# A change to a kernel

A Trainium2 kernel in raw Bass. Each change is traced through the code before it is run; then its result is given, and at the end why.

## The inputs

The reference program's inputs, by name, type and shape:

~~~text
dense_ctx: float32 [1024, 16]
ids: int32 [1024, 39]
tbl_0: float32 [1250, 16]
tbl_1: float32 [12500, 16]
tbl_2: float32 [125000, 16]
tbl_3: float32 [1000, 16]
tbl_4: float32 [125000, 16]
tbl_5: float32 [1250, 16]
tbl_6: float32 [125000, 16]
tbl_7: float32 [1250, 16]
tbl_8: float32 [125000, 16]
tbl_9: float32 [1000, 16]
tbl_10: float32 [125000, 16]
tbl_11: float32 [1250, 16]
tbl_12: float32 [125000, 16]
tbl_13: float32 [125000, 16]
tbl_14: float32 [1250, 16]
tbl_15: float32 [1250, 16]
tbl_16: float32 [125000, 16]
tbl_17: float32 [1000, 16]
tbl_18: float32 [125000, 16]
tbl_19: float32 [1000, 16]
tbl_20: float32 [12500, 16]
tbl_21: float32 [1000, 16]
tbl_22: float32 [1000, 16]
tbl_23: float32 [125000, 16]
tbl_24: float32 [1250, 16]
tbl_25: float32 [125000, 16]
tbl_26: float32 [125000, 16]
tbl_27: float32 [12500, 16]
tbl_28: float32 [1250, 16]
tbl_29: float32 [1000, 16]
tbl_30: float32 [1250, 16]
tbl_31: float32 [125000, 16]
tbl_32: float32 [125000, 16]
tbl_33: float32 [1250, 16]
tbl_34: float32 [1250, 16]
tbl_35: float32 [1000, 16]
tbl_36: float32 [12500, 16]
tbl_37: float32 [12500, 16]
tbl_38: float32 [1250, 16]
W_top1: float32 [208, 512]
b_top1: float32 [512]
W_top2: float32 [512, 256]
b_top2: float32 [256]
W_top3: float32 [256, 1]
L0_rec_W0: float32 [1521, 128]
L0_rec_W1: float32 [2496, 128]
~~~

## The kernel

This version passes the check below. Lines that stand in the diff are not repeated here, as marked.

~~~python
from contextlib import ExitStack
import numpy as np
import concourse.bass as bass
from concourse import mybir
ALU = mybir.AluOpType
ACT = mybir.ActivationFunctionType
AX = mybir.AxisListType
F32 = mybir.dt.float32
F32R = mybir.dt.float32r
BF16 = mybir.dt.bfloat16
I32 = mybir.dt.int32
P = 128
BATCH, FIELDS, DIM, MAPS = 1024, 39, 16, 128
NEXT = MAPS // 2
DENSE, TOP1, TOP2 = 16, 512, 256
BLOCKS = BATCH // P
QUARTERS = 4
TILES = BLOCKS * QUARTERS
DT = DIM // QUARTERS
BANK = 512
COLS = DT * P
PAIR = 2
WIDE = PAIR * COLS
SHIFTS = FIELDS // 2 + 1
REP = 3
ROWS0 = REP * FIELDS
CH0 = -(-SHIFTS // REP)
CH1 = -(-FIELDS // 2)
PARTS = 3
# ... lines 30 to 65 stand in the diff
    for s in range(SHIFTS):
        for f in range(FIELDS):
            g = (f + s) % FIELDS
            a[s % REP * FIELDS + f, s // REP] = f * FIELDS + g
            if s:
                b[s % REP * FIELDS + f, s // REP] = g * FIELDS + f
    return a, b
def selections():
    sel = np.zeros((PARTS, FIELDS, SELS, P), np.float32)
    for s in range(SHIFTS):
        for f in range(FIELDS):
            for g in (f, (f + s) % FIELDS):
                sel[:, g, s // REP, s % REP * FIELDS + f] = 1
    for f in range(FIELDS):
        sel[:, f, CH0 + f // 2, f % 2 * NEXT:f % 2 * NEXT + NEXT] = 1
    return sel.reshape(PARTS * FIELDS, SELS, P)
def own_squares():
    fold = np.zeros((ROWS0, CH0, FIELDS), np.float32)
    for s in range(SHIFTS):
        for f in range(FIELDS):
            for g in {f, (f + s) % FIELDS}:
                fold[s % REP * FIELDS + f, s // REP, g] = -1 if s else 2
    return fold
def build(nc, ids, tables, sel_in, fold_in, w0a_in, w0b_in, w1_in, dense_in, top1_in, b1_in, top2_in, b2_in,
          top3_in, eye_in, out):
# ... lines 91 to 124 stand in the diff
        def sem(name):
# ... lines 126 to 131 stand in the diff
        hid = sb("hid", [P, RING, COLS])
        maps = sb("maps", [P, 2, QUARTERS, COLS])
        squares = sb("squares", [P, NSQ, WIDE])
        products = sb("products", [P, NKEPT, WIDE])
        zh = sb("zh", [P, NBUF, WIDE], F32R)
        zl = sb("zl", [P, NBUF, WIDE], F32R)
        wh = sb("wh", [P, SELS, MAPS], F32R)
        wl = sb("wl", [P, SELS, MAPS], F32R)
# ... lines 140 to 160 stand in the diff
        ids_loaded = sem("ids_loaded")
        w_loaded = sem("w_loaded")
        sel_loaded = sem("sel_loaded")
        top_loaded = sem("top_loaded")
# ... lines 165 to 170 stand in the diff
        filled = sem("filled")
        copied = sem("copied")
        squared = sem("squared")
        multiplied = sem("multiplied")
        rounded = sem("rounded")
        low_v = sem("low_v")
        low_p = sem("low_p")
        summed = sem("summed")
        hid_ready = sem("hid_ready")
        direct_ready = sem("direct_ready")
# ... lines 181 to 230 stand in the diff
            def gather(f):
                pool.indirect_dma_start(rows[:, f * DIM:(f + 1) * DIM], None, tables[f],
                                        bass.IndirectOffsetOnAxis(ap=ids_now[:, f:f + 1], axis=0)).then_inc(gathered, 16)
            def gather_share(tables_, n, of):
                k = len(tables_)
                for f in tables_[k * n // of:k * (n + 1) // of]:
                    gather(f)
            def slots_of(e, i):
                if e < 0:
                    return
                b, at = place_of(e)
                start = GATHER_FIRST if e >= head else per_block - head
                if at == start and b + 2 < BLOCKS:
                    pool.wait_ge(ids_loaded, 16 * (b + 3) + i * 16)
                    pool.wait_ge(split, 4 * (b + 1) + 2 + i * 4)
                s = e - LOW_LAG
                if kind_of(s) == "0":
                    pool.wait_ge(squared, through("steps0", s, i))
# ... lines 249 to 255 stand in the diff
                if at >= start and b + 2 < BLOCKS:
                    gather_share(range(FIRST_TABLES), at - start, per_block - start)
                if at < GATHER_REST and 0 <= b < BLOCKS - 1:
                    gather_share(range(FIRST_TABLES, FIELDS), at, GATHER_REST)
            pool.wait_ge(ids_loaded, 16)
            for f in range(FIELDS):
                gather(f)
            timeline(pool, slots_of)
        @block.vector
        def _(dve):
            rows_df = rows[:].rearrange("p (f d) -> p d f", d=DIM)
            def split_rows(n, b, i):
                if n == 0:
# ... lines 269 to 274 stand in the diff
                if n == 1:
                    ins = dve.tensor_tensor(rest[:], rows_df, parts[:, :, 0, :], ALU.subtract)
                if n == 2:
                    ins = dve.tensor_copy(parts[:, :, 1, :], rest[:])
                if n == 3:
# ... lines 280 to 312 stand in the diff
                for c in range(BLOCKS):
                    if last["0", QUARTERS * c + QUARTERS - 1] + SUM_LAG == e:
# ... lines 315 to 320 stand in the diff
            w1h = wh[:, CH0:SELS, :].rearrange("p c m -> p (c m)")
            w1l = wl[:, CH0:SELS, :].rearrange("p c m -> p (c m)")
            dve.wait_ge(w_loaded, 64)
            dve.tensor_tensor(stage_w0a, stage_w0a, stage_w0b, ALU.add).then_inc(setup_v, 1)
# ... lines 325 to 332 stand in the diff
            dve.tensor_copy(w0h, stage_w0a)
            dve.tensor_copy(w1h, stage_w1).then_inc(setup_v, 1)
            dve.wait_ge(setup_v, 5)
            dve.tensor_tensor(w0l, stage_w0a, w0h.bitcast(F32), ALU.subtract)
            dve.tensor_tensor(w1l, stage_w1, w1h.bitcast(F32), ALU.subtract).then_inc(w_ready, 1)
# ... lines 338 to 368 stand in the diff
                act.wait_ge(summed, through("steps", last["0", tile], i))
                act.activation(hid[0:NEXT, tile % RING, :], a[0:NEXT], ACT.Relu)
                act.activation(hid[NEXT:P, tile % RING, :], a[0:NEXT], ACT.Relu).then_inc(hid_ready, 1)
                if tile >= QUARTERS and tile % QUARTERS == 0:
                    act.wait_ge(direct_feats, tile // QUARTERS + i)
                act.activation(maps[NEXT:P, 0, tile % QUARTERS, :], a[NEXT:P], ACT.Relu).then_inc(direct_ready, 1)
            def relu1(tile, i):
                act.wait_ge(summed, through("steps", last["1", tile], i))
# ... lines 377 to 385 stand in the diff
                    copy_out(e, i)
                for tile in range(TILES):
                    if last["0", tile] + RELU_LAG == e:
                        relu0(tile, i)
# ... lines 390 to 434 stand in the diff
            def product(e, i, low):
# ... lines 436 to 448 stand in the diff
                    ins.then_inc(summed, 1)
                    return
                if c == 0 and kind == "0" and tile == 2:
# ... lines 452 to 458 stand in the diff
                else:
                    pe.wait_ge(rounded, through("steps1", e, i))
                for n in chunks:
                    for w_ in (wh, wl):
# ... lines 463 to 473 stand in the diff
                ins = pe.matmul(acc[0][0:FIELDS, 0:MAPS], fold[:, c, :], stage_w0a[:, c * MAPS:(c + 1) * MAPS],
                                start=(c == 0), stop=(c == CH0 - 1))
# ... lines 476 to 504 stand in the diff
    nc = bacc.Bacc("TRN2", target_bir_lowering=False, num_devices=1)
    arrays = {}
    def given(name, a):
        a = np.ascontiguousarray(a)
        arrays[name] = a
        return nc.dram_tensor(name, a.shape, mybir.dt.from_np(a.dtype), kind="ExternalInput").ap()
    def rows_of(w, index):
        w = np.concatenate([w, np.zeros((1, w.shape[1]), w.dtype)])
        return w[index].reshape(index.shape[0], -1)
    w0 = np.asarray(inputs["L0_rec_W0"])
    w1 = np.asarray(inputs["L0_rec_W1"])
    a, b = pairs()
    w1_at = np.arange(CH1)[None, :] * P + np.arange(P)[:, None]
    w1_at[w1_at >= FIELDS * NEXT] = -1
    t1 = np.asarray(inputs["W_top1"])
    top1 = np.zeros((P, 2, TOP1), t1.dtype)
    top1[:, 0] = t1[NEXT:NEXT + MAPS]
    top1[NEXT:, 1] = t1[0:NEXT]
    top1[0:DENSE, 1] = t1[NEXT + MAPS:]
    args = [
        given("ids_dram", np.asarray(inputs["ids"]).reshape(BLOCKS, P, FIELDS)),
        [given(f"tbl_{f}_dram", np.asarray(inputs[f"tbl_{f}"])) for f in range(FIELDS)],
        given("sel_dram", selections().reshape(PARTS * FIELDS, SELS * P)),
        given("fold_dram", own_squares()),
# ... lines 529 to 535 stand in the diff
        given("b2_dram", np.asarray(inputs["b_top2"]).reshape(-1, P).T),
        given("top3_dram", np.asarray(inputs["W_top3"]).reshape(-1, P).T),
        given("eye_dram", np.eye(P, dtype=np.float32)),
        nc.dram_tensor("y_dram", (1, BATCH), F32, kind="ExternalOutput").ap(),
    ]
    build(nc, *args)
    r = run_bass_kernel_spmd(nc, [arrays], core_ids=[0])
    return r.results[0]["y_dram"].reshape(BATCH, 1)
~~~

## The check

Each version is built for the chip and then run in the instruction-level simulator with its race detector on. The run must end, and the outputs must be finite and agree with the reference within bounds. A version can fail by a data race, a semaphore race, a deadlock, NaN or inf, wrong values, a read of memory that it has not written, or a refusal by the build. The simulator fills memory that was never written with NaN and refuses most reads of bytes that still belong to an earlier tile. The race detector takes semaphore waits and drains, with what follows from them, as order. Queue order serves between TensorE's matmuls and transposes, except in the row-tile case below; on another engine it does not order a compute instruction's write after an earlier compute instruction's read, whatever the distance. It also counts as data races, when nothing orders them, two engines on one PSUM bank and 32-partition quadrant, reads included; two matmuls from different row tiles of one tiling mode into one bank and quadrant; and two Pool instructions in which different Q7 cores both read or both write the same 16 partitions, the cores being counted from each operand's start partition. A wait on an engine's compute instruction covers its earlier compute instructions. Most reads of SBUF or PSUM bytes last written under another tensor's name are refused, padding included.

## Change 1, to the kernel above

~~~diff
--- before.py
+++ after.py
@@ -30,36 +30,52 @@
 SELS = CH0 + CH1
 STEPS0 = -(-CH0 // PAIR)
 STEPS1 = CH1 // PAIR
-TILE_EVENTS = "110" * STEPS0 + "1T1"
-AHEAD = {"1": 0, "0": 2, "T": 3}
-POOL_LOW = (0,)
+BLOCK_EVENTS = ("1D0110110110DT1", "1D01101M10110DT1", "1D01N10110110DT1", "1D0110110110DT1")
+AHEAD = {"1": 0, "P": 0, "D": 0, "0": 2, "T": 3}
+LAYER1 = "1PD"
+TOWER = "MNY"
 RING = 4
 LOOK = 3
 PE_LOW_LAG = 1
 HEAD_EVENTS = [("T", 0), ("T", 1)] + [("0", 0)] * STEPS0 + [("0", 1)] * STEPS0 + [("T", 2)] + [("-", None)] * 4
+TAIL_EVENTS = [("-", None)] * 6 + [(k, BLOCKS - 1) for k in TOWER]
 SLOTS = 3
 NBUF = 7
 NSQ = 4
-NKEPT = 2
+NKEPT = 4
+STORE_LAG = 2
+LEAD = 4
 LOW_LAG = 1
 RELU_LAG = 3
 SUM_LAG = RELU_LAG + 2
-GATHER_FIRST, FIRST_TABLES = 21, 29
+GATHER_FIRST, FIRST_TABLES = 21, 30
 GATHER_REST = 13
 SPLIT_AT = 16
 def plan():
     events, done = [], {}
-    def add(kind, tile):
-        if tile is None or tile < TILES:
-            n = done.get((kind, tile), 0)
-            done[kind, tile] = n + 1
-            events.append((kind, tile, PAIR * n))
+    def add(kind, at):
+        if kind in AHEAD and at >= TILES:
+            return
+        if kind in TOWER and at < 0:
+            kind = "-"
+        layer = "1" if kind in LAYER1 else kind
+        n = done.get((layer, at), 0)
+        done[layer, at] = n + 1
+        events.append((kind, at, PAIR * n))
     for kind, tile in HEAD_EVENTS:
         add(kind, tile)
     for t in range(TILES):
-        for kind in TILE_EVENTS:
-            add(kind, t + AHEAD[kind])
+        for kind in BLOCK_EVENTS[t % QUARTERS]:
+            add(kind, t // QUARTERS - 1 if kind in TOWER else t + AHEAD[kind])
+    for kind, b in TAIL_EVENTS:
+        add(kind, b)
     return events
+def spread_steps():
+    found = set()
+    for kinds in BLOCK_EVENTS:
+        steps = [k for k in kinds if k in LAYER1]
+        found |= {n for n, k in enumerate(steps) if k == "D"}
+    return sorted(found)
 def pairs():
     a = -np.ones((ROWS0, CH0), np.int64)
     b = -np.ones((ROWS0, CH0), np.int64)
@@ -91,34 +107,40 @@
     events = plan()
     n_ev = len(events)
     head = len(HEAD_EVENTS)
-    per_tile = len(TILE_EVENTS)
-    per_block = QUARTERS * per_tile
-    tile_at = [head + per_tile * t for t in range(TILES - max(AHEAD.values()))]
+    per_block = sum(map(len, BLOCK_EVENTS))
+    block_at = [head + per_block * b for b in range(BLOCKS)]
     KR = PARTS * FIELDS
-    counted = {"fills": "T01p", "steps": "01p", "copies": "T", "steps0": "0", "steps1": "1p",
-               "kept": "p", "low_v": "1", "low_p": "0p"}
-    def by_pool(e):
-        return events[e][0] == "0" or (events[e][0] == "1" and e >= head and
-                                       (e - head) % per_tile in POOL_LOW and (e - head) // per_tile < len(tile_at))
+    SPREAD = spread_steps()
+    FIELDS_STEP = 2 * PAIR
+    NF = FIELDS_STEP * len(SPREAD)
+    counted = {"fills": "T01P" + TOWER, "slots": "T01P" + TOWER, "steps": "01PD", "copies": "T", "steps0": "0",
+               "steps1": LAYER1, "kept": "PD", "low_v": "1", "low_p": "0PD"}
     upto = {}
     for name, kinds in counted.items():
         n, upto[name] = 0, []
-        for e, (kind, _, _) in enumerate(events):
-            n += ("p" if kind == "1" and by_pool(e) else kind) in kinds
+        for kind, _, _ in events:
+            n += kind in kinds
             upto[name].append(n)
-    a_block = {name: to[tile_at[2 * QUARTERS]] - to[tile_at[QUARTERS]] for name, to in upto.items()}
+    a_block = {name: to[block_at[2]] - to[block_at[1]] for name, to in upto.items()}
+    assert not (a_block["slots"] % SLOTS or a_block["steps"] % NBUF or a_block["steps0"] % NSQ or a_block["kept"] % NKEPT)
     def through(name, e, i):
         return upto[name][e] + i * a_block[name]
     first, last = {}, {}
     for e, (kind, tile, c) in enumerate(events):
-        first.setdefault((kind, tile), e)
-        last[kind, tile] = e
+        layer = "1" if kind in LAYER1 else kind
+        first.setdefault((layer, tile), e)
+        last[layer, tile] = e
     def buf(e):
         return (upto["steps"][e] - 1) % NBUF
     def sq(e):
         return (upto["steps0"][e] - 1) % NSQ
     def kept(e):
         return (upto["kept"][e] - 1) % NKEPT
+    def slot_of(e):
+        return slot[(upto["slots"][e] - 1) % SLOTS]
+    def user_before(e, name, back):
+        n = upto[name][e] - back
+        return None if n < 1 else upto[name].index(n)
     with ExitStack() as ctx:
         def sb(name, shape, dt=F32):
             return ctx.enter_context(nc.sbuf_tensor(name, shape, dt))
@@ -126,6 +148,8 @@
             return ctx.enter_context(nc.semaphore(name))
         ids_now = sb("ids_now", [P, FIELDS], I32)
         rows = sb("rows", [P, FIELDS * DIM])
+        rows_kept = sb("rows_kept", [P, DIM, NF])
+        xrows = sb("xrows", [NF, RING, COLS])
         rest = sb("rest", [P, DIM, FIELDS])
         parts = sb("parts", [P, DIM, PARTS, FIELDS], BF16)
         xparts = sb("xparts", [KR, RING, COLS], BF16)
@@ -140,21 +164,22 @@
         sel = sb("sel", [KR, SELS, P], BF16)
         fold = sb("fold", [ROWS0, CH0, FIELDS])
         eye = sb("eye", [P, P], BF16)
-        feat_c = sb("feat_c", [P, BATCH])
-        feat_d = sb("feat_d", [P, BATCH])
+        eye_f = sb("eye_f", [P, P])
+        feat_c = sb("feat_c", [P, P])
+        feat_d = sb("feat_d", [P, P])
+        act1 = sb("act1", [P, TOP1 // P, P])
+        act2 = sb("act2", [P, TOP2 // P, P])
         top1 = sb("top1", [P, 2, TOP1])
         top2 = sb("top2", [P, TOP1 // P, TOP2])
         top3 = sb("top3", [P, TOP2 // P])
         b1 = sb("b1", [P, TOP1 // P])
         b2 = sb("b2", [P, TOP2 // P])
-        y_row = sb("y_row", [1, BATCH])
-        stage_sel = sb("stage_sel", [KR, SELS * P])
+        y_row = sb("y_row", [1, P + BATCH])
+        x_dram = nc.dram_tensor("x_dram", (RING, 2, NF // 2, COLS), F32, kind="Internal").ap()
+        stage_sel = maps[:].rearrange("p a q c -> p (a q c)")[0:KR, 0:SELS * P]
         stage_w1 = squares[:].rearrange("p a c -> p (a c)")[:, 0:CH1 * MAPS]
         stage_w0a = squares[:].rearrange("p a c -> p (a c)")[0:ROWS0, CH1 * MAPS:SELS * MAPS]
-        stage_w0b = maps[:].rearrange("p a q c -> p (a q c)")[0:ROWS0, 0:CH0 * MAPS]
-        stage_eye = maps[:].rearrange("p a q c -> p (a q c)")[:, CH0 * MAPS:CH0 * MAPS + P]
-        act1 = squares[:].rearrange("p a c -> p (a c)").rearrange("p (m n) -> p m n", m=TOP1 // P)
-        act2 = maps[:].rearrange("p a q c -> p (a q c)")[:, 0:TOP2 // P * BATCH].rearrange("p (m n) -> p m n", m=TOP2 // P)
+        stage_w0b = products[:, 0, 0:CH0 * MAPS][0:ROWS0]
         psum = ctx.enter_context(nc.psum_tensor("psum", [P, 8, BANK], F32))
         slot = [psum[:, PAIR * s:PAIR * s + PAIR, :] for s in range(SLOTS)]
         acc = [psum[:, SLOTS * PAIR + s, :] for s in range(2)]
@@ -165,6 +190,9 @@
         gathered = sem("gathered")
         split = sem("split")
         setup_v = sem("setup_v")
+        spread = [sem(f"spread{n}") for n in range(NKEPT)]
+        x_stored = sem("x_stored")
+        dense_loaded = sem("dense_loaded")
         folded = sem("folded")
         w_ready = sem("w_ready")
         sel_ready = sem("sel_ready")
@@ -181,50 +209,89 @@
         cur_ready = sem("cur_ready")
         direct_feats = sem("direct_feats")
         cur_feats = sem("cur_feats")
-        top1_mm = sem("top1_mm")
         top1_act = sem("top1_act")
-        top2_mm = sem("top2_mm")
         top2_act = sem("top2_act")
-        top3_mm = sem("top3_mm")
         y_ready = sem("y_ready")
         stored = sem("stored")
         block = ctx.enter_context(nc.Block())
         loop_from, loop_to = 1, BLOCKS - 2
         def timeline(engine, slots_of):
-            for e in range(-LOOK, tile_at[QUARTERS * loop_from]):
+            for e in range(-max(LOOK, LEAD), block_at[loop_from]):
                 slots_of(e, 0)
             with engine.Fori(0, loop_to - loop_from) as i:
-                for e in range(tile_at[QUARTERS * loop_from], tile_at[QUARTERS * (loop_from + 1)]):
+                for e in range(block_at[loop_from], block_at[loop_from + 1]):
                     slots_of(e, i)
-            for e in range(tile_at[QUARTERS * loop_to], n_ev + SUM_LAG + 4):
+            for e in range(block_at[loop_to], n_ev + SUM_LAG):
                 slots_of(e, 0)
+        def wait_low(engine, e, i):
+            if events[e][0] == "1":
+                engine.wait_ge(low_v, through("low_v", e, i))
+            else:
+                engine.wait_ge(low_p, through("low_p", e, i))
+        def spreads(e):
+            return sum(events[x][0] == "D" and kept(x) == kept(e) for x in range(e + 1))
         def kind_of(e):
             return events[e][0] if 0 <= e < n_ev else None
         def place_of(e):
             return (e - head) // per_block, (e - head) % per_block
         @block.sync
         def _(sp):
-            def load_ids(b):
-                sp.dma_start(ids_now[:], ids[b]).then_inc(ids_loaded, 16)
-            load_ids(0)
+            def spread_x(e, i):
+                _, tile, c = events[e]
+                was = user_before(e, "kept", NKEPT)
+                if was is not None:
+                    wait_low(sp, was, i)
+                if isinstance(i, int):
+                    sp.wait_ge(x_stored, 32 * (tile + 1))
+                row = FIELDS_STEP * SPREAD.index(c // PAIR)
+                for half in range(2):
+                    src = x_dram[tile % RING, half, row // 2:row // 2 + PAIR, :]
+                    sp.dma_start(products[half * NEXT:half * NEXT + NEXT, kept(e), :].rearrange("p (n c) -> p n c", n=PAIR),
+                                 src.partition_broadcast(NEXT)).then_inc(spread[kept(e)], 16)
+            def store_x(e, i):
+                tile = events[e][1]
+                sp.wait_ge(copied, through("copies", e, i))
+                for half in range(2):
+                    if half and not isinstance(i, int):
+                        sp.wait_ge(x_stored, 32 * tile + i * (32 * QUARTERS))
+                    sp.dma_start(x_dram[tile % RING, half], xrows[half * (NF // 2):(half + 1) * (NF // 2), tile % RING, :]).then_inc(x_stored, 16)
+            def load_ids(b, i):
+                src = ids[b] if isinstance(i, int) else ids[bass.ds(b + i, 1)].rearrange("a p f -> (a p) f")
+                sp.dma_start(ids_now[:], src).then_inc(ids_loaded, 16)
+            def load_dense(b, i):
+                src = dense_in[b] if isinstance(i, int) else dense_in[bass.ds(b + i, 1)].rearrange("a d n -> (a d) n")
+                sp.dma_start(feat_d[0:DENSE, :], src).then_inc(dense_loaded, 16)
+            def slots_of(e, i):
+                b, at = place_of(e)
+                if kind_of(e + LEAD) == "D":
+                    spread_x(e + LEAD, i)
+                if kind_of(e - STORE_LAG) == "T":
+                    store_x(e - STORE_LAG, i)
+                if e >= head and at == GATHER_FIRST - 3 and b + 2 < BLOCKS:
+                    sp.wait_ge(gathered, (b + 2) * (16 * FIELDS) + i * (16 * FIELDS))
+                    load_ids(b + 2, i)
+                if kind_of(e - 1) == "M" and events[e - 1][1] + 1 < BLOCKS:
+                    sp.wait_ge(filled, through("fills", e - 1, i))
+                    load_dense(events[e - 1][1] + 1, i)
+            load_ids(0, 0)
             sp.dma_start(stage_w0a, w0a_in).then_inc(w_loaded, 16)
             sp.dma_start(stage_w0b, w0b_in).then_inc(w_loaded, 16)
             sp.dma_start(fold[:], fold_in).then_inc(w_loaded, 16)
             sp.dma_start(stage_w1, w1_in).then_inc(w_loaded, 16)
-            sp.dma_start(stage_sel[:], sel_in).then_inc(sel_loaded, 16)
-            sp.dma_start(stage_eye, eye_in).then_inc(sel_loaded, 16)
+            sp.dma_start(stage_sel, sel_in).then_inc(sel_loaded, 16)
+            sp.dma_start(eye_f[:], eye_in).then_inc(sel_loaded, 16)
             sp.dma_start(top1[:], top1_in).then_inc(top_loaded, 16)
             sp.dma_start(top2[:], top2_in).then_inc(top_loaded, 16)
             sp.dma_start(top3[:], top3_in).then_inc(top_loaded, 16)
             sp.dma_start(b1[:], b1_in).then_inc(top_loaded, 16)
             sp.dma_start(b2[:], b2_in).then_inc(top_loaded, 16)
             sp.wait_ge(setup_v, 1)
-            sp.dma_start(feat_d[0:DENSE, :], dense_in).then_inc(top_loaded, 16)
-            with sp.Fori(1, BLOCKS) as b:
-                sp.wait_ge(gathered, b * (16 * FIELDS))
-                sp.dma_start(ids_now[:], ids[bass.ds(b, 1)].rearrange("a p f -> (a p) f")).then_inc(ids_loaded, 16)
-            sp.wait_ge(y_ready, 2)
-            sp.dma_start(out, y_row[:]).then_inc(stored, 16)
+            load_dense(0, 0)
+            sp.wait_ge(gathered, 16 * FIELDS)
+            load_ids(1, 0)
+            timeline(sp, slots_of)
+            sp.wait_ge(y_ready, BLOCKS + 1)
+            sp.dma_start(out, y_row[:, P:]).then_inc(stored, 16)
             sp.wait_ge(stored, 16)
         @block.gpsimd
         def _(pool):
@@ -249,7 +316,7 @@
                     k, q, w = buf(s), sq(s), COLS * min(PAIR, CH0 - events[s][2])
                     pool.tensor_tensor(zl[0:ROWS0, k, 0:w], squares[0:ROWS0, q, 0:w],
                                        zh[0:ROWS0, k, 0:w].bitcast(F32), ALU.subtract).then_inc(low_p, 1)
-                if kind_of(s) == "1" and by_pool(s):
+                if kind_of(s) in ("P", "D"):
                     pool.wait_ge(rounded, through("steps1", s, i))
                     pool.tensor_tensor(zl[:, buf(s), :], products[:, kept(s), :], zh[:, buf(s), :].bitcast(F32),
                                        ALU.subtract).then_inc(low_p, 1)
@@ -269,6 +336,10 @@
                     dve.wait_ge(gathered, 16 * FIELDS * (b + 1) + i * (16 * FIELDS))
                     if b > 0:
                         dve.wait_ge(filled, through("fills", first["T", QUARTERS * b - 1], i))
+                    for k, step in enumerate(SPREAD):
+                        to = rows_kept[:].rearrange("p d (h n) -> p d n h", h=2)[:, :, k * PAIR:(k + 1) * PAIR, :]
+                        src = rows_df[:, :, step * FIELDS_STEP:(step + 1) * FIELDS_STEP]
+                        dve.tensor_copy(to, src.rearrange("p d (n h) -> p d n h", h=2))
                     ins = dve.tensor_copy(parts[:, :, 0, :], rows_df)
                 else:
                     dve.wait_ge(split, 4 * b + n + i * 4)
@@ -280,33 +351,37 @@
                     ins = dve.tensor_tensor(parts[:, :, 2, :], rest[:], parts[:, :, 1, :], ALU.subtract)
                 ins.then_inc(split, 1)
             def multiply(e, i):
-                _, tile, c = events[e]
+                kind, tile, c = events[e]
                 if c == 0:
                     dve.wait_ge(hid_ready, tile + 1 + i * QUARTERS)
-                dve.wait_ge(filled, through("fills", e, i))
-                s = to = slot[e % SLOTS]
-                if by_pool(e):
-                    to = products[:, kept(e), :].rearrange("p (a b) -> p a b", a=PAIR)
-                    if upto["kept"][e] > NKEPT:
-                        was = max(x for x in range(e) if upto["kept"][x] == upto["kept"][e] - NKEPT and by_pool(x)
-                                  and events[x][0] == "1")
-                        dve.wait_ge(low_p, through("low_p", was, i))
-                dve.tensor_tensor(to, s, hid[:, tile % RING:tile % RING + 1, :].to_broadcast([P, PAIR, COLS]),
+                to = products[:, kept(e), :].rearrange("p (a b) -> p a b", a=PAIR)
+                if kind == "D":
+                    src = to
+                    dve.wait_ge(spread[kept(e)], 32 * spreads(e) + i * (32 * a_block["kept"] // NKEPT))
+                else:
+                    src = slot_of(e)
+                    dve.wait_ge(filled, through("fills", e, i))
+                    if kind == "1":
+                        to = src
+                    elif user_before(e, "kept", NKEPT) is not None:
+                        wait_low(dve, user_before(e, "kept", NKEPT), i)
+                dve.tensor_tensor(to, src, hid[:, tile % RING:tile % RING + 1, :].to_broadcast([P, PAIR, COLS]),
                                   ALU.mult).then_inc(multiplied, 1)
             def low(e, i):
                 dve.wait_ge(rounded, through("steps1", e, i))
-                dve.tensor_tensor(zl[:, buf(e), :], slot[e % SLOTS].rearrange("p a b -> p (a b)"),
+                dve.tensor_tensor(zl[:, buf(e), :], slot_of(e).rearrange("p a b -> p (a b)"),
                                   zh[:, buf(e), :].bitcast(F32), ALU.subtract).then_inc(low_v, 1)
             def sum_dims(which, feat, lo, b, i, ready, feats):
                 dve.wait_ge(ready, QUARTERS * (b + 1) + i * QUARTERS)
-                to = feat[lo:P, b * P:b * P + P] if isinstance(i, int) else feat[lo:P, bass.ds(b * P + i * P, P)]
-                dve.tensor_reduce(to, maps[lo:P, which].rearrange("p q (d b) -> p b (q d)", d=DT),
+                if b > 0:
+                    dve.wait_ge(filled, through("fills", first["M", b - 1], i))
+                dve.tensor_reduce(feat[lo:P, :], maps[lo:P, which].rearrange("p q (d b) -> p b (q d)", d=DT),
                                   AX.X, ALU.add).then_inc(feats, 1)
             def slots_of(e, i):
                 b, at = place_of(e)
-                if kind_of(e) == "1":
+                if kind_of(e) in ("1", "P", "D"):
                     multiply(e, i)
-                if kind_of(e - LOW_LAG) == "1" and not by_pool(e - LOW_LAG):
+                if kind_of(e - LOW_LAG) == "1":
                     low(e - LOW_LAG, i)
                 if e >= head and b + 1 < BLOCKS and SPLIT_AT <= at < SPLIT_AT + 4:
                     split_rows(at - SPLIT_AT, b + 1, i)
@@ -315,6 +390,7 @@
                         sum_dims(0, feat_d, NEXT, c, i, direct_ready, direct_feats)
                     if last["1", QUARTERS * c + QUARTERS - 1] + SUM_LAG == e:
                         sum_dims(1, feat_c, 0, c, i, cur_ready, cur_feats)
+            dve.memset(act2[:], 0.0)
             dve.memset(feat_d[0:NEXT, :], 0.0).then_inc(setup_v, 1)
             w0h = wh[0:ROWS0, 0:CH0, :].rearrange("p c m -> p (c m)")
             w0l = wl[0:ROWS0, 0:CH0, :].rearrange("p c m -> p (c m)")
@@ -325,8 +401,8 @@
             dve.wait_ge(setup_v, 2)
             dve.tensor_scalar(stage_w0a, stage_w0a, 0.5, None, ALU.mult).then_inc(setup_v, 1)
             dve.wait_ge(sel_loaded, 32)
-            dve.tensor_copy(sel[:].rearrange("p s m -> p (s m)"), stage_sel[:])
-            dve.tensor_copy(eye[:], stage_eye).then_inc(sel_ready, 1)
+            dve.tensor_copy(sel[:].rearrange("p s m -> p (s m)"), stage_sel)
+            dve.tensor_copy(eye[:], eye_f[:]).then_inc(sel_ready, 1)
             dve.wait_ge(folded, 1)
             dve.tensor_copy(stage_w0a[0:FIELDS, 0:MAPS], acc[0][0:FIELDS, 0:MAPS]).then_inc(setup_v, 1)
             dve.wait_ge(setup_v, 4)
@@ -338,31 +414,29 @@
             for n in range(4):
                 split_rows(n, 0, 0)
             timeline(dve, slots_of)
-            for n in range(2):
-                dve.wait_ge(top3_mm, n + 1)
-                dve.tensor_copy(y_row[:, n * BANK:(n + 1) * BANK], psum[0:1, 4 + n, :]).then_inc(y_ready, 1)
         @block.scalar
         def _(act):
             def copy_out(e, i):
                 act.wait_ge(filled, through("fills", e, i))
-                src = slot[e % SLOTS][0:KR, 0, :].bitcast(BF16)[:, 0:COLS]
-                act.copy(xparts[:, events[e][1] % RING, :], src).then_inc(copied, 1)
+                src = slot_of(e)[0:KR, 0, :].bitcast(BF16)[:, 0:COLS]
+                act.copy(xparts[:, events[e][1] % RING, :], src)
+                act.copy(xrows[:, events[e][1] % RING, :], slot_of(e)[0:NF, 1, :]).then_inc(copied, 1)
             def square(e, i):
                 act.wait_ge(filled, through("fills", e, i))
-                if upto["steps0"][e] > NSQ:
-                    was = max(x for x in range(e) if upto["steps0"][x] == upto["steps0"][e] - NSQ and events[x][0] == "0")
-                    act.wait_ge(low_p, through("low_p", was, i))
+                was = user_before(e, "steps0", NSQ)
+                if was is not None:
+                    wait_low(act, was, i)
                 if upto["steps"][e] > NBUF:
                     act.wait_ge(summed, through("steps", e, i) - NBUF)
                 n = min(PAIR, CH0 - events[e][2])
-                src = slot[e % SLOTS][0:ROWS0, 0:n, :].rearrange("p a b -> p (a b)")
+                src = slot_of(e)[0:ROWS0, 0:n, :].rearrange("p a b -> p (a b)")
                 act.activation(squares[0:ROWS0, sq(e), 0:n * COLS], src, ACT.Square)
                 act.activation(zh[0:ROWS0, buf(e), 0:n * COLS], src, ACT.Square).then_inc(squared, 1)
             def round_high(e, i):
                 act.wait_ge(multiplied, through("steps1", e, i))
                 if upto["steps"][e] > NBUF:
                     act.wait_ge(summed, through("steps", e, i) - NBUF)
-                src = products[:, kept(e), :] if by_pool(e) else slot[e % SLOTS].rearrange("p a b -> p (a b)")
+                src = slot_of(e).rearrange("p a b -> p (a b)") if kind_of(e) == "1" else products[:, kept(e), :]
                 act.copy(zh[:, buf(e), :], src).then_inc(rounded, 1)
             def relu0(tile, i):
                 a = acc[(tile + 1) % 2]
@@ -377,9 +451,29 @@
                 if tile >= QUARTERS and tile % QUARTERS == 0:
                     act.wait_ge(cur_feats, tile // QUARTERS + i)
                 act.activation(maps[:, 1, tile % QUARTERS, :], acc[tile % 2], ACT.Relu).then_inc(cur_ready, 1)
+            def copy_y(e, b, i):
+                at = (b + 1) * P + i * P
+                to = y_row[:, at:at + P] if isinstance(i, int) else y_row[:, bass.ds(at, P)]
+                act.copy(to, slot_of(e)[0:1, 1, 0:P]).then_inc(y_ready, 1)
+            def tower(e, i):
+                kind, b, _ = events[e]
+                act.wait_ge(filled, through("fills", e, i))
+                if kind == "M":
+                    for m in range(TOP1 // P):
+                        ins = act.activation(act1[:, m, :], slot_of(e)[:, 0, m * P:(m + 1) * P], ACT.Relu, bias=b1[:, m:m + 1])
+                    ins.then_inc(top1_act, 1)
+                    copy_y(e, b - 1, i)
+                if kind == "N":
+                    for m in range(TOP2 // P):
+                        ins = act.activation(act2[:, m, :], slot_of(e)[:, 0, m * P:(m + 1) * P], ACT.Relu, bias=b2[:, m:m + 1])
+                    ins.then_inc(top2_act, 1)
+                if kind == "Y":
+                    copy_y(e, b, i)
             def slots_of(e, i):
-                if kind_of(e) == "1":
+                if kind_of(e) in ("1", "P", "D"):
                     round_high(e, i)
+                if kind_of(e) in ("M", "N", "Y"):
+                    tower(e, i)
                 if kind_of(e) == "0":
                     square(e, i)
                 if kind_of(e) == "T":
@@ -390,45 +484,70 @@
                     if last["1", tile] + RELU_LAG == e:
                         relu1(tile, i)
             act.wait_ge(w_ready, 1)
+            act.wait_ge(top_loaded, 5 * 16)
             timeline(act, slots_of)
-            act.wait_ge(top_loaded, 6 * 16)
-            for n in range(2):
-                for m in range(TOP1 // P):
-                    act.wait_ge(top1_mm, n * (TOP1 // P) + m + 1)
-                    act.activation(act1[:, m, n * BANK:(n + 1) * BANK], psum[:, n * 4 + m, :], ACT.Relu,
-                                   bias=b1[:, m:m + 1]).then_inc(top1_act, 1)
-            for n in range(2):
-                for m in range(TOP2 // P):
-                    act.wait_ge(top2_mm, n * (TOP2 // P) + m + 1)
-                    act.activation(act2[:, m, n * BANK:(n + 1) * BANK], psum[:, n * 2 + m, :], ACT.Relu,
-                                   bias=b2[:, m:m + 1]).then_inc(top2_act, 1)
         @block.tensor
         def _(pe):
+            def third_layer(e, b, i):
+                if b >= 0 or not isinstance(i, int):
+                    pe.wait_ge(top2_act, b + 1 + i)
+                for q in range(TOP2 // P):
+                    ins = pe.matmul(slot_of(e)[0:1, 1, 0:P], top3[:, q:q + 1], act2[:, q, :],
+                                    start=(q == 0), stop=(q == TOP2 // P - 1))
+                return ins
             def fill(e, i):
                 kind, tile, c = events[e]
-                uses = [x for x in range(e % SLOTS, e, SLOTS) if events[x][0] != "-"]
-                if uses:
-                    was = uses[-1]
-                    if events[was][0] == "T":
+                was = user_before(e, "slots", SLOTS)
+                if was is not None:
+                    of, b = events[was][:2]
+                    if of == "T":
                         pe.wait_ge(copied, through("copies", was, i))
-                    elif events[was][0] == "0":
+                    elif of == "0":
                         pe.wait_ge(squared, through("steps0", was, i))
-                    elif by_pool(was):
+                    elif of == "P":
                         pe.wait_ge(multiplied, through("steps1", was, i))
+                    elif of == "M":
+                        pe.wait_ge(y_ready, b + 1 + i)
+                    elif of == "N":
+                        pe.wait_ge(top2_act, b + 1 + i)
                     else:
                         pe.wait_ge(low_v, through("low_v", was, i))
-                to = slot[e % SLOTS]
+                to = slot_of(e)
+                if kind == "Y":
+                    third_layer(e, tile, i).then_inc(filled, 1)
+                    return
+                if kind == "M":
+                    third_layer(e, tile - 1, i)
+                    pe.wait_ge(dense_loaded, 16 * (tile + 1) + i * 16)
+                    pe.wait_ge(direct_feats, tile + 1 + i)
+                    pe.wait_ge(cur_feats, tile + 1 + i)
+                    for m in range(TOP1 // P):
+                        for q, f in enumerate((feat_c, feat_d)):
+                            ins = pe.matmul(to[:, 0, m * P:(m + 1) * P], top1[:, q, m * P:(m + 1) * P], f[:],
+                                            start=(q == 0), stop=(q == 1))
+                    ins.then_inc(filled, 1)
+                    return
+                if kind == "N":
+                    pe.wait_ge(top1_act, tile + 1 + i)
+                    for m in range(TOP2 // P):
+                        for q in range(TOP1 // P):
+                            ins = pe.matmul(to[:, 0, m * P:(m + 1) * P], top2[:, q, m * P:(m + 1) * P], act1[:, q, :],
+                                            start=(q == 0), stop=(q == TOP1 // P - 1))
+                    ins.then_inc(filled, 1)
+                    return
                 if kind == "T":
                     pe.wait_ge(split, 4 * (tile // QUARTERS) + 4 + i * 4)
                     flat = to[0:KR, 0, :].bitcast(BF16)
                     for d in range(DT):
                         src = parts[:, tile % QUARTERS * DT + d, :, :].rearrange("p r f -> p (r f)")
-                        ins = pe.transpose(flat[:, d * P:(d + 1) * P], src, eye[:])
+                        pe.transpose(flat[:, d * P:(d + 1) * P], src, eye[:])
+                    for d in range(DT):
+                        ins = pe.transpose(to[0:NF, 1, d * P:(d + 1) * P], rows_kept[:, tile % QUARTERS * DT + d, :], eye_f[:])
                     ins.then_inc(filled, 1)
                     return
                 if kind == "0" and c == 0:
                     pe.wait_ge(copied, through("copies", first["T", tile], i))
-                m, s, end = (P, CH0 + c, SELS) if kind == "1" else (ROWS0, c, CH0)
+                m, s, end = (ROWS0, c, CH0) if kind == "0" else (P, CH0 + c, SELS)
                 for n in range(min(PAIR, end - s)):
                     ins = pe.matmul(to[0:m, n, :], sel[:, s + n, 0:m], xparts[:, tile % RING, :], start=True, stop=True)
                 ins.then_inc(filled, 1)
@@ -436,13 +555,10 @@
                 kind, tile, c = events[e]
                 k = buf(e)
                 r, w, end = (ROWS0, c, CH0) if kind == "0" else (P, CH0 + c, SELS)
-                a = acc[(tile + 1 - int(kind)) % 2]
+                a = acc[(tile + 1) % 2] if kind == "0" else acc[tile % 2]
                 chunks = range(min(PAIR, end - w))
                 if low:
-                    if by_pool(e):
-                        pe.wait_ge(low_p, through("low_p", e, i))
-                    else:
-                        pe.wait_ge(low_v, through("low_v", e, i))
+                    wait_low(pe, e, i)
                     for n in chunks:
                         ins = pe.matmul(a, wh[0:r, w + n, :], zl[0:r, k, n * COLS:(n + 1) * COLS],
                                         start=False, stop=(w + n == end - 1))
@@ -452,7 +568,7 @@
                     pe.wait_ge(direct_ready, 1)
                 if c == 0 and kind == "0" and tile >= 3:
                     pe.wait_ge(cur_ready, tile - 2 + i * QUARTERS)
-                if c == 0 and kind == "1":
+                if c == 0 and kind in LAYER1:
                     pe.wait_ge(direct_ready, min(tile + 2, TILES) + i * QUARTERS)
                 if kind == "0":
                     pe.wait_ge(squared, through("steps0", e, i))
@@ -463,11 +579,11 @@
                         pe.matmul(a, w_[0:r, w + n, :], zh[0:r, k, n * COLS:(n + 1) * COLS],
                                   start=(c == 0 and n == 0 and w_ is wh), stop=False)
             def slots_of(e, i):
-                if kind_of(e) in ("0", "1"):
+                if kind_of(e) in ("0", "1", "P", "D"):
                     product(e, i, low=False)
-                if kind_of(e + LOOK) in ("T", "0", "1"):
+                if kind_of(e + LOOK) in ("T", "0", "1", "P", "M", "N", "Y"):
                     fill(e + LOOK, i)
-                if kind_of(e - PE_LOW_LAG) in ("0", "1"):
+                if kind_of(e - PE_LOW_LAG) in ("0", "1", "P", "D"):
                     product(e - PE_LOW_LAG, i, low=True)
             pe.wait_ge(setup_v, 3)
             for c in range(CH0):
@@ -476,29 +592,8 @@
             ins.then_inc(folded, 1)
             pe.wait_ge(sel_ready, 1)
             pe.wait_ge(w_ready, 1)
+            pe.wait_ge(top_loaded, 5 * 16)
             timeline(pe, slots_of)
-            pe.wait_ge(top_loaded, 6 * 16)
-            pe.wait_ge(direct_feats, BLOCKS)
-            pe.wait_ge(cur_feats, BLOCKS)
-            for n in range(2):
-                for m in range(TOP1 // P):
-                    for q, f in enumerate((feat_c, feat_d)):
-                        ins = pe.matmul(psum[:, n * 4 + m, :], top1[:, q, m * P:(m + 1) * P],
-                                        f[:, n * BANK:(n + 1) * BANK], start=(q == 0), stop=(q == 1))
-                    ins.then_inc(top1_mm, 1)
-            for n in range(2):
-                pe.wait_ge(top1_act, (n + 1) * (TOP1 // P))
-                for m in range(TOP2 // P):
-                    for q in range(TOP1 // P):
-                        ins = pe.matmul(psum[:, n * 2 + m, :], top2[:, q, m * P:(m + 1) * P],
-                                        act1[:, q, n * BANK:(n + 1) * BANK], start=(q == 0), stop=(q == TOP1 // P - 1))
-                    ins.then_inc(top2_mm, 1)
-            for n in range(2):
-                pe.wait_ge(top2_act, (n + 1) * (TOP2 // P))
-                for q in range(TOP2 // P):
-                    ins = pe.matmul(psum[0:1, 4 + n, :], top3[:, q:q + 1], act2[:, q, n * BANK:(n + 1) * BANK],
-                                    start=(q == 0), stop=(q == TOP2 // P - 1))
-                ins.then_inc(top3_mm, 1)
 def kernel(**inputs):
     import concourse.bacc as bacc
     from concourse.bass_utils import run_bass_kernel_spmd
@@ -529,7 +624,7 @@
         given("w0a_dram", rows_of(w0, a)),
         given("w0b_dram", rows_of(w0, b)),
         given("w1_dram", rows_of(w1, w1_at)),
-        given("dense_dram", np.asarray(inputs["dense_ctx"]).T),
+        given("dense_dram", np.asarray(inputs["dense_ctx"]).reshape(BLOCKS, P, DENSE).transpose(0, 2, 1)),
         given("top1_dram", top1),
         given("b1_dram", np.asarray(inputs["b_top1"]).reshape(-1, P).T),
         given("top2_dram", np.asarray(inputs["W_top2"]).reshape(-1, P, TOP2).transpose(1, 0, 2)),
~~~

### Trace

**Step 1. The hunks in order.**
- Constants: per-tile event strings with kinds D (product fed by DMA), M, N, Y (tower); NKEPT 4, LEAD 4, STORE_LAG 2; `plan` and `spread_steps`.
- Counts: a new `slots` numbering replaces `e % SLOTS`; `user_before` is added.
- Buffers: `rows_kept`, `xrows`, `eye_f`, small `feat_c`/`feat_d`, `act1`/`act2`, a longer `y_row`, DRAM `x_dram`; staging moves to `maps` and `products`.
- Semaphores: `spread[0..3]`, `x_stored`, `dense_loaded` added; `top*_mm` removed.
- SP runs the timeline: `spread_x`, `store_x`, `load_ids`, `load_dense`.
- Pool handles lows of P and D. DVE fills `rows_kept`, multiplies D in place and sums per block.
- ACT copies `xrows` and runs the tower. PE adds fp32 transposes and the tower fills. The closing tower is removed. The dense input is reshaped.

**Step 2. Plan and periodicity.** The strings are 15, 16, 16 and 15 long, so a block has 62 events; the head has 15. Each string has ten layer-1 steps, with D at steps 1 and 8. So `SPREAD` is [1, 8] and `NF` is 8. Per block: slots 13*4+2 = 54 (divisible by 3), steps 56 (by 7), steps0 16 (by 4), kept 8 (by 4). The assert holds. Block 7 has 51 events, the tail 9, so `n_ev` is 509.

**Step 3. Space and staging.** The printed SBUF tensors sum to about 190,000 bytes per partition, well below 208 KiB. `stage_sel` needs 3456 of the 4096 columns of `maps`; `stage_w0b` needs 896 of 1024 in `products` slot 0. Could a spread overwrite `stage_w0b` early? The first spread needs `x_stored`, which needs `copied`, and ACT starts behind `act.wait_ge(w_ready, 1)`. That closes it.

**Step 4. Field layout.** `rows_kept` column h*4+k*2+n holds field step*4+2n+h. `x_dram[.., half, row//2:..]` takes rows 0..1 or 2..3, broadcast onto 64 partitions. `selections` puts field f at partition half f%2, so values match. The fp32 transposes give [8,128] in bank 1 of the slot, beside the bf16 ones in bank 0. DVE rewrites `rows_kept` only after `filled` of the previous block's last T.

**Step 5. Tower.** M0 falls in block 1 at position 22. `third_layer(e, -1, 0)` waits for 0 and reads `act2`, zeroed by `dve.memset(act2[:], 0.0)`; the result goes to `y_row[0:128]`, which is not stored. M1..M7 write blocks 0..6 and Y writes 1024:1152. `y_ready` ends at 8+1 = `BLOCKS + 1`. In the tail, with the last layer-1 event at L, PE fills M at slot L+4, while `cur_feats` comes from DVE slot L+5, itself needing ACT slot L+3 and PE slot L+1. N then waits for ACT's M tower, which needs only M's fill. No cycle appears.

**Step 6. `feat_c` in the loop.** The current-layer sum for block 0 sits at position 4 of block 1, so in the loop `if b > 0` is false on every trip. Is M(i-1)'s read of `feat_c` then unordered at trip i? `cur_ready` at 4(i+1) needs `relu1`, which needs `summed` from a PE instruction issued after that M fill. A wait on it covers the fill, so the order holds.

**Step 7. Ids and gathers.** SP waits 1248 on `gathered` at position 18 of block 0, then loads ids 2. Pool starts block 2 only at `ids_loaded` 48, so no later gather can supply that count. Loop trips load blocks 3..7. `dense_loaded` rises by 16 per M, each load behind that M's `filled`.

**Step 8. `spread[kept]`.** Two DMAs give 32 per use, and a reuse waits for `low_p` of the user four back, which followed its multiply. Only one use is in flight per semaphore; the wait value is 32*uses+64i. This one is sound.

**Step 9. `x_stored`, head.** T0 and T1 are events 0 and 1, so `store_x` runs at slots 2 and 3 and issues four DMAs, each `.then_inc(x_stored, 16)`, with nothing but `copied` waits between them. D of tile 0 is event 16; `spread_x` runs at slot 12, before slot 12's store of T2, with `sp.wait_ge(x_stored, 32 * (tile + 1))`, that is 32. By then 64 increments are outstanding. Does something make the first 32 belong to tile 0? The Trainium skill's DMA page says completion is not FIFO per issuing engine, and that with two DMAs in flight on one semaphore a wait can pass on the later one's increments. So tile 1's increments can help meet the wait for tile 0. No later line separates T0's stores from T1's.

**Step 10. `x_stored`, loop.** `spread_x` has no wait on it there. The only wait is `sp.wait_ge(x_stored, 32 * tile + i * (32 * QUARTERS))`, placed between the halves. For tile 6 (slot 0 of block 1) that is 192, while half 0 has already been issued and can bring the count to 208. Sixteen increments of half 0 can replace sixteen of tile 5's half 1. Middle trips repeat this with 128 more per trip. The last static blocks return to the form of step 9: tile 31 waits for 1024 when every store has been issued, so that one is exact, but tile 28's is not.

**Step 11. Consequence.** If such a wait passes early, the spread reads `x_dram` while its store is still landing, a data race behind the ambiguous wait. The ambiguous wait itself is met first, at the head.

**Step 12. Remaining places.** PSUM: M uses bank 1 for one row and bank 0 for four closed groups; reuse waits for `y_ready` or `top2_act`, ACT's last reads of those slots. `act1` and `act2` rewrites follow `filled` of a PE fill queued behind their readers. No other fault appears.

**Step 13. Weighing.** The one exposed place is `x_stored`: several stores in flight share it, and waits ask for less than has been issued. It is present from the first spread. The early-read race follows from it and ranks second. A pass would need DMAs of one queue to be taken as completing in order. The forecast is a semaphore race.

Verdict before the run: it fails with a semaphore race (chance of passing: 33 in 100).

### Result

The version failed with a semaphore race.

~~~text
SemaphoreRace: SP (I-75) waits for semaphore $111 x_stored >= 32, which can be met by SP (I-69) (incremented it to 16), SP (I-70) (incremented it to 32) and also by SP (I-72) (incremented it to 48), SP (I-73) (incremented it to 64): on hardware the wait may pass after either.
~~~

## Trying a fix

Step 9 found this fault: SP (I-75) waits for `x_stored` >= 32, tile 0's stores (I-69, I-70), while tile 1's (I-72, I-73) raise the same count to 64. Step 10's loop form is the same slip. A repair needs one semaphore per ring place and a full-count wait before each spread, loop included.

~~~diff
--- before.py
+++ after.py
@@ -192,5 +192,5 @@
         setup_v = sem("setup_v")
         spread = [sem(f"spread{n}") for n in range(NKEPT)]
-        x_stored = sem("x_stored")
+        x_stored = [sem(f"x_stored{n}") for n in range(RING)]
         dense_loaded = sem("dense_loaded")
         folded = sem("folded")
@@ -242,6 +242,5 @@
                 if was is not None:
                     wait_low(sp, was, i)
-                if isinstance(i, int):
-                    sp.wait_ge(x_stored, 32 * (tile + 1))
+                sp.wait_ge(x_stored[tile % RING], 32 * (tile // RING + 1) + i * (32 * QUARTERS // RING))
                 row = FIELDS_STEP * SPREAD.index(c // PAIR)
                 for half in range(2):
@@ -253,7 +252,5 @@
                 sp.wait_ge(copied, through("copies", e, i))
                 for half in range(2):
-                    if half and not isinstance(i, int):
-                        sp.wait_ge(x_stored, 32 * tile + i * (32 * QUARTERS))
-                    sp.dma_start(x_dram[tile % RING, half], xrows[half * (NF // 2):(half + 1) * (NF // 2), tile % RING, :]).then_inc(x_stored, 16)
+                    sp.dma_start(x_dram[tile % RING, half], xrows[half * (NF // 2):(half + 1) * (NF // 2), tile % RING, :]).then_inc(x_stored[tile % RING], 16)
             def load_ids(b, i):
                 src = ids[b] if isinstance(i, int) else ids[bass.ds(b + i, 1)].rearrange("a p f -> (a p) f")
~~~

Each semaphore now gets 32 per use, and SP issues tile t+4's stores only after its own wait for tile t's full count, so no uncounted increment can meet that wait. A loop trip adds one use, hence 32 per trip. The spread's completion also orders the reuse of `xrows` and `x_dram` through DVE, ACT and PE. Three more semaphores are the small cost; the main risk is a fault in the tower or the spreads that the early stop hid. Chance of passing: 76 in 100.

The patched version passed the check.

The run confirms the cure in the simulator for the three hunks together; it was not run on a chip. No hunk is proven alone. "A repair needs one semaphore per ring place" is too strict: one semaphore also serves if each tile's stores are waited for before the next tile's. Stores of different tiles may still overlap; the loop's spreads now wait for their tile's stores. A tile's second wait repeats its first.

## Why change 1 failed

The Trainium skill's DMA page gives the hazard: completion is not FIFO per issuing engine, and two DMAs in flight on one semaphore can let a wait pass early. The rule for a wait for at least a count: an increment that it does not count is safe if it is ordered after the wait, or after the increments that the wait counts. It races only when it is ordered after neither, as tile 1's are here. The two halves of a tile may share a semaphore, since the wait asks for both. Before the change there was no `x_stored`: products were filled through PSUM, behind `filled`.

A chip would be exposed too. That page says HWDGE posts 16 − k at once. Each half covers 4 partitions, so k is at most 4, and four stores can post 48 before any data lands (not run).

The trace in hindsight. The forecast was right, and by the real cause. Step 9 decided it and holds. The recount gives 62 events per block, 54 slots, 56 steps, 509 events, 192 and 208 for tile 6, and 1248 on `gathered`. Step 10's loop form, the second place on the same semaphore, is not named by the message; the patched version has neither that wait between the halves nor the shared semaphore. Step 11's early read of `x_dram` was not reported; the same repair closes it, since each spread now waits for its own tile's two stores. The pass supports the closures of steps 3 to 8 and 12 for the simulator. One slip is in step 1, without effect on the forecast: it lists Y among the kinds of the per-tile strings, but Y stands only in the tail, through `TOWER`.

To carry over. When a change issues several DMAs that increment one semaphore, list for each wait the increments that it does not count. One that is ordered neither after the wait nor after the counted increments can meet it. Then give each group of transfers that is waited for together its own semaphore, or wait for one group's full count before the next group on that semaphore is issued.
